# A change to a kernel

A Trainium2 kernel in raw Bass. Each change is traced through the code before it is run; then its result is given, and at the end why.

## The inputs

From the reference program:

~~~python
kernel_name = 'mk_recurrent_d2_jaxref_r8_b607f4'
~~~

The reference program's inputs, by name, type and shape:

~~~text
L0_attn_x: float32 [8, 512, 128]
L0_attn_w_qkv: float32 [128, 384]
L0_attn_b_qkv: float32 [384]
L0_attn_w_proj: float32 [128, 128]
L0_attn_b_proj: float32 [128]
L0_ffn_router_w: float32 [128, 8]
L0_ffn_w1: float32 [8, 128, 352]
L0_ffn_v1: float32 [8, 128, 352]
L0_ffn_w2: float32 [8, 352, 128]
L0_ffn_bias: float32 [128]
L1_attn_Wq: float32 [128, 128]
L1_attn_Wk: float32 [128, 128]
L1_attn_Wv: float32 [128, 128]
L1_attn_Wc: float32 [128, 128]
L1_attn_Ltri: float32 [16, 8, 8]
L1_ffn_Wr: float32 [128, 8]
L1_ffn_br: float32 [8]
L1_ffn_Wi: float32 [8, 128, 512]
L1_ffn_bi: float32 [8, 512]
L1_ffn_Wg: float32 [8, 128, 512]
L1_ffn_bg: float32 [8, 512]
L1_ffn_Wo: float32 [8, 512, 128]
L1_ffn_bo: float32 [8, 128]
L1_ffn_gamma: float32 [8, 128]
L1_ffn_beta: float32 [8, 128]
~~~

## The kernel

This version passes the check below. Parts that the changes do not touch are left out, as marked.

~~~python
from contextlib import ExitStack
import concourse.bass as bass
from concourse import mybir
F32 = mybir.dt.float32
F32R = mybir.dt.float32r
BF16 = mybir.dt.bfloat16
I32 = mybir.dt.int32
U32 = mybir.dt.uint32
ALU = mybir.AluOpType
ACT = mybir.ActivationFunctionType
AX = mybir.AxisListType.X
P = 128
EXPERTS = 8
SEQS = 8
SEQ = 512
QT = SEQ // P
TOK_TILES = SEQS * QT
# ... lines 18 to 25 stand in the diff
def build(nc, x, w_qkv, b_qkv, w_proj, b_proj, router_w, w1, v1, w2, ffn_bias,
          Wq, Wk, Wv, Wc, Ltri, Wr, br, Wi, bi, Wg, bg, Wo, bo, gamma, beta, out):
    D = x.shape[2]
    F0 = w1.shape[2]
    F1 = Wi.shape[2]
    SCALE = float(HD) ** -0.5
    CH = [[(0, 128), (128, 128), (256, F0 - 256)], [(c * 128, 128) for c in range(F1 // 128)]]
    DX = D + 2
    slots_x = [nc.dram_tensor(f"slots_x{L}", [TILES * TILE, DX], F32, kind="Internal").ap() for L in range(2)]
    TOKENS, TOKEN_ROW = SEQS * SEQ, TILES * TILE
# ... lines 36 to 38 left out
    q_halves = nc.dram_tensor("q_halves", [SEQS, HEADS, 32, SEQ], F32, kind="Internal").ap()
    k_halves = nc.dram_tensor("k_halves", [SEQS, HEADS, 32, SEQ], F32, kind="Internal").ap()
    ctx = ExitStack()
    with ctx:
        def sb(name, shape, dt=F32):
            return ctx.enter_context(nc.sbuf_tensor(name, shape, dt))
        def sem(name):
            return ctx.enter_context(nc.semaphore(name))
        ps = ctx.enter_context(nc.psum_tensor("ps", [P, 8, 512], F32))
        xres = sb("xres", [P, TOK_TILES, D])
        xn = sb("xn", [P, TOK_TILES, DX])
        attn = sb("attn", [P, TOK_TILES, D])
        xT_hi = sb("xT_hi", [P, SEQS, SEQ], F32R)
        xT_lo = sb("xT_lo", [P, SEQS, SEQ], F32R)
        ident = sb("ident", [P, P])
        before = sb("before", [P, P], BF16)
        ones_b = sb("ones_b", [P, 1], BF16)
        before64 = sb("before64", [CHOICES, CHOICES])
        ones64 = sb("ones64", [CHOICES, P])
# ... lines 58 to 64 stand in the diff
        one_row = sb("one_row", [1, P])
        cols = sb("cols", [P, 3])
        kmask = sb("kmask", [P, 4])
        krows = sb("krows", [P, 1])
        bproj_bc = sb("bproj_bc", [P, D])
        fbias_bc = sb("fbias_bc", [P, D])
        br_bc = sb("br_bc", [P, EXPERTS])
        bqkv_row = sb("bqkv_row", [1, 3 * D])
# ... lines 73 to 97 left out
        top = sb("top", [P, TOK_TILES, 2])
        pick = sb("pick", [P, TOK_TILES, EXPERTS])
        kmax = sb("kmax", [P, TOK_TILES])
        lmax = sb("lmax", [P, TOK_TILES])
        hot = sb("hot", [P, TOK_TILES, 2, EXPERTS])
        hot_b = sb("hot_b", [P, TOK_TILES, 2, EXPERTS], BF16)
        wsel = sb("wsel", [P, TOK_TILES, 2])
# ... lines 105 to 110 stand in the diff
        posw = sb("posw", [P, CHOICES, EXPERTS])
        posf = sb("posf", [P, CHOICES])
        pos = sb("pos", [P, CHOICES], U32)
        ecmp = sb("ecmp", [1, TILES, EXPERTS - 1])
        eidf = sb("eidf", [1, TILES])
        eid = sb("eid", [1, TILES], I32)
        tree = sb("tree", [P, CHOICES, 6])
        rden = sb("rden", [P, QT, 4])
# ... lines 119 to 133 stand in the diff
            def take(*shape, dt=F32):
                count[0] += 1
                return space.enter_context(nc.sbuf_tensor(f"stage{len(stages)}_{count[0]}", [P, *shape], dt)
                                           )[tuple([slice(None)] * (1 + len(shape)))]
            stages.append(space)
            return take, lambda *shape: take(*shape, dt=F32R)
        stages = []
        take, take_r = stage()
        NZ = TILES * TILE // P
        SLOT_PARTS = [(a, min(a + 12, NZ)) for a in range(0, NZ, 12)]
        N_SLOT = 16 * len(SLOT_PARTS)
        LOADS_AT, LOADS = 12 * SEQ, 8 * F1 + 14 * D + 8 * DX
        zeros = take(NZ, DX)
        stages[-1].close()
        take, take_r = stage()
        probs = take(2, 4, SEQ)
        vT = take(SEQ)
        o_sb = take(SEQ)
        onorm = take(QT, D)
        onT = take(SEQ)
        raw = take(2, F1)
        raw_halves = take_r(2, 2, F1)
        take(NZ * DX - 18 * SEQ)
        Hi = take_r(2, SEQ)
        Lo = take_r(2, SEQ)
        vaug = take(2, QT, HEADS, 32)
        Ks = take_r(GROUPS, SEQ)
        Qs = take_r(GROUPS, SEQ)
        stages[-1].close()
        take, take_r = stage()
        stages[-1].close()
        take, take_r = stage()
        xs = take_r(4, 2, P)
        qkv = take(4, 3, D)
        qT = take(4, P)
        state = take(8, D)
        y1 = take(4, D)
        y1T = take(2, P)
        take(LOADS_AT + LOADS - 38 * P)
        kv = take(4, HEADS, HD, HD)
        qkv_sum = take(HEADS, HD, HD)
        stages[-1].close()
        take, take_r = stage()
        gT_hi = take_r(2, TILE)
        gT_lo = take_r(2, TILE)
# ... lines 179 to 192 stand in the diff
        yg = take(4, 2, QT, D)
        zg = take(2, QT, D)
        sg = take(2, QT, D)
        stages[-1].close()
        ld_x = [sem(f"ld_x{n}") for n in range(3)]
        ld_a = sem("ld_a")
        ld_b = sem("ld_b")
# ... lines 200 to 219 left out
        gT_mm, ghi_set, glo_set = two("gT_mm"), two("ghi_set"), two("glo_set")
        gate_mm, up_mm, act_set = two("gate_mm"), two("up_mm"), two("act_set")
        h_set, down_mm, y_read = two("h_set"), two("down_mm"), two("y_read")
        xb_set, y_set = sem("xb_set"), (None, sem("y_set1"))
        est_chain, evar_set, erstd_set, xhat_set = (
            sem("est_chain"), sem("evar_set"), sem("erstd_set"), sem("xhat_set"))
        rows_go = sem("rows_go")
        shift_set = sem("shift_set")
        y_stored = [[sem(f"y_stored{L}{r}") for r in range(2)] for L in range(2)]
        gathered = [sem(f"gathered{n}") for n in range(4)]
        z_ready, silu_set, x_set = two("z_ready"), two("silu_set"), two("x_set")
        rows_weighted, gated_set = sem("rows_weighted"), sem("gated_set")
# ... lines 232 to 251 left out
        def spread(ap, axis, shape):
            return ap.unsqueeze(axis).to_broadcast(shape)
# ... lines 254 to 257 left out
        def split3(pe, out_ap, w_hi_ap, w_lo_ap, x_hi_ap, x_lo_ap, start=True, stop=True):
            pe.matmul(out_ap, w_hi_ap, x_hi_ap, start=start, stop=False)
            pe.matmul(out_ap, w_hi_ap, x_lo_ap, start=False, stop=False)
            return pe.matmul(out_ap, w_lo_ap, x_hi_ap, start=False, stop=stop)
# ... lines 262 to 280 left out
        def load_output(eng, b, n):
            at = TOKEN_ROW + n * TOKENS + b * SEQ
            eng.dma_start(yg[:, b % 4, n, :, :], token_y[at:at + SEQ, :].rearrange("(t p) d -> p t d", p=P)
# ... lines 284 to 286 left out
        def outer_product(eng, s):
            four = [P, HEADS, HD, HD]
            by_head = qkv[:, s % 4, :, :].rearrange("p n (h r) -> p n h r", r=HD)
            return eng.tensor_tensor(kv[:, s % 4, :, :, :], spread(by_head[:, 1, :, :], 2, four),
                                     spread(by_head[:, 2, :, :], 3, four), ALU.mult)
# ... lines 292 to 311 left out
        def _(sp):
# ... lines 313 to 372 left out
            def expert_loads(L, first=False):
# ... lines 374 to 378 left out
                def load_up(i, r, e=None):
                    e = expert_of(i) if e is None else e
                    sp.dma_start(wu[:, r, :, 0:2 * F].bitcast(F32),
                                 halves_w[L][bass.ds(e, 1), :, :, :].rearrange("a p h n -> (a p) h n")
                                 ).then_inc(up_in[L][r], 16)
                def load_x(i, r, e=None):
                    sp.dma_start(xg[:, r, :, :].rearrange("p k d -> p (k d)"),
                                 slots_x[L][bass.ds(i * TILE, TILE), :].rearrange("(p k) d -> p (k d)", p=P)
# ... lines 387 to 389 left out
                def load_bo(r, e):
                    sp.dma_start(bo_row[:, r, :], bo[bass.ds(e, 1), :].to_broadcast([P, D])).then_inc(xg_in[1][r], 16)
                def load_down(i, r, e=None):
                    e = expert_of(i) if e is None else e
                    wd = down[bass.ds(e, 1), :, :].rearrange("a f n -> (a f) n")
                    if L == 0:
                        sp.dma_start(wdn[:, r, 0:2, :],
                                     wd[0:2 * P, :].rearrange("(c p) n -> p c n", p=P)).then_inc(dn_in[L][r], 16)
                        sp.dma_start(wdn[0:F - 2 * P, r, 2, :], wd[2 * P:F, :]).then_inc(dn_in[L][r], 16)
                    else:
                        sp.dma_start(wdn[:, r, :, :],
# ... lines 401 to 426 left out
                def refill(i, r, down=True):
# ... lines 428 to 434 left out
                    if L == 1:
                        sp.wait_ge(xb_set, i + 1)
# ... lines 437 to 445 left out
                    refill(k * 2, 0)
                    refill(k * 2 + 1, 1)
                refill(TILES - 3, 0)
                sp.wait_ge(down_mm[L], (TILES - 2) * nch)
                load_down(TILES - 1, 0)
                if L == 1:
                    sp.wait_ge(y_set[1], TILES - 2)
# ... lines 453 to 459 stand in the diff
                    load_output(sp, b, 0)
            def store_out(b):
                sp.wait_ge(x_set[1], b + 1)
                sp.dma_start(out[b, :, :].rearrange("(t p) d -> p t d", p=P),
                             xres[:, QT * b:QT * (b + 1), :]).then_inc(stored, 16)
            expert_loads(0, first=True)
            expert_loads(0)
# ... lines 467 to 487 left out
        def _(pool):
# ... lines 489 to 497 left out
            fill(half[:, :], -0.5)
# ... lines 499 to 501 left out
            def keep(ap, pattern, base, mult, op=ALU.is_ge, fill_with=0.0):
                pool.affine_select(out=ap, in_=ap, compare_op=op, fill=fill_with, base=base,
                                   pattern=pattern, channel_multiplier=mult).then_inc(pool_con, 1)
            keep(ident[:, :], [[-1, P]], 0, 1, ALU.not_equal, 1.0)
            keep(before[:, :], [[1, P]], -1, -1)
            keep(before64[:, :], [[1, CHOICES]], -1, -1)
            keep(causal[:, :], [[1, P]], 0, -1)
# ... lines 509 to 515 stand in the diff
            keep(kmask[:, :], [[-32, 4]], -24, 1)
            pool.wait_ge(pool_con, 19)
            keep(kmask[:, :], [[32, 4]], 25, -1)
            def clear(n):
                a, b = SLOT_PARTS[n]
                pool.memset(zeros[:, a:b, :], 0.0).then_inc(zero_set, 1)
            clear(0)
            def empty_slots():
                pool.wait_ge(halves_out, 96)
                pool.wait_ge(zero_set, len(SLOT_PARTS))
                pool.iota(zeros[:, :, D:D + 1], [[1, NZ], [0, 1]], base=0, channel_multiplier=NZ,
# ... lines 527 to 531 left out
            def copy_slots():
                for n, (a, b) in enumerate(SLOT_PARTS):
                    pool.wait_ge(slots_zero, N_SLOT + 16 * n)
                    pool.dma_start(slots_x[1].rearrange("(p a) d -> p (a d)", p=P)[:, a * DX:b * DX],
                                   slots_x[0].rearrange("(p a) d -> p (a d)", p=P)[:, a * DX:b * DX]
                                   ).then_inc(slots_zero, 16)
            links = [26]
            def link(ins):
                ins.then_inc(pool_con, 1)
                links[0] += 1
                pool.wait_ge(pool_con, links[0])
            def routing():
# ... lines 544 to 546 left out
                pool.tensor_tensor(carry[:, :, :], spread(before64[:, :], 2, C3), spread(tot[:, :], 1, C3),
                                   ALU.mult).then_inc(carry_set[0], 1)
                pool.wait_ge(hot_set[0], 2)
                link(pool.tensor_tensor(posw[:, :, :], posw[:, :, :], spread(off[:, :], 1, W3), ALU.add))
                link(pool.tensor_tensor(posw[:, :, :], posw[:, :, :],
                                        hot[:, :, :, :].rearrange("p t k e -> p (t k) e"), ALU.mult))
                link(pool.tensor_tensor(tree[:, :, 0:4], posw[:, :, 0:4], posw[:, :, 4:8], ALU.add))
                link(pool.tensor_tensor(tree[:, :, 4:6], tree[:, :, 0:2], tree[:, :, 2:4], ALU.add))
                link(pool.tensor_tensor(posf[:, :], tree[:, :, 4], tree[:, :, 5], ALU.add))
# ... lines 556 to 558 left out
            def diagonal_weights():
                pool.wait_ge(ld_b, 16 * N_B)
                pool.tensor_copy(ldiag[:, :, :], spread(ltri[:, :], 1, [P, HEADS, HD])).then_inc(pool_con, 1)
# ... lines 562 to 598 left out
            def token_root(L, b):
                t = slice(b * QT, (b + 1) * QT)
                pool.wait_ge(veps_set[L], b + 1)
                pool.tensor_tensor(rstd[:, t], veps[:, t], half[:, t], ALU.pow).then_inc(rstd_set[L], 1)
# ... lines 603 to 606 left out
            def norm_and_scatter(L):
# ... lines 608 to 613 left out
                for n in range(2):
# ... lines 615 to 617 left out
                    pool.iota(xn[:, :, D:D + 1], [[P, TOK_TILES], [0, 1]], base=TOKEN_ROW + n * TOKENS, channel_multiplier=1,
                              allow_small_or_imprecise_dtypes=True).then_inc(row_set, 1)
                    pool.wait_ge(pos_set[L], 1)
                    pool.tensor_copy(xn[:, :, D + 1:DX], wsel[:, :, n:n + 1]).then_inc(row_set, 1)
# ... lines 622 to 631 left out
                            piece = n * (TOK_TILES // 2) + t // 2
                            if piece >= 5:
                                pool.wait_ge(onorm_set, piece - 4)
                            split_piece(piece)
            def experts(L):
                def add_bias(i, r, k):
                    pool.wait_ge(xg_in[L][r], (k + 1) * 32)
# ... lines 639 to 662 stand in the diff
                            out=token_y, out_offset=bass.IndirectOffsetOnAxis(ap=ids_now[:, r, q:q + 1], axis=0),
                            in_=ysb[:, r, q, :], in_offset=None).then_inc(y_stored[L][r], 16)
                if L == 0:
                    def rows(i, r):
                        rows_of_tile(i, r)
                        scatter(i, r)
                    rows(0, 0)
                    for i in (2, 3):
                        rows(i - 1, 1 - i % 2)
                    for k in range(2, TILES // 2):
                        for r in range(2):
                            rows(k * 2 + r - 1, 1 - r)
# ... lines 675 to 681 stand in the diff
                    add_bias(i, r, k)
                    rows = not (isinstance(i, int) and i < 2)
                    if rows:
                        rows_of_tile(i - 2, r)
# ... lines 686 to 692 stand in the diff
                for k in range(2, TILES // 2):
                    for r in range(2):
                        tile(k * 2 + r, r, k)
                tile(TILES - 1, 0, TILES // 2)
                rows_of_tile(TILES - 2, 1)
# ... lines 698 to 705 stand in the diff
                if b + 1 < len(SLOT_PARTS):
                    clear(b + 1)
            diagonal_weights()
            empty_slots()
            pool.memset(vaug[:, :, :, :, HD:HD + 1], 1.0).then_inc(vaug_const, 1)
            routing()
            norm_and_scatter(0)
# ... lines 713 to 721 left out
        def _(pe):
# ... lines 723 to 781 left out
            def totals(L, bank):
                pe.wait_ge(hot_set[L], 1)
                for e in range(EXPERTS):
                    mm = pe.matmul(ps[0:CHOICES, bank, e:e + 1],
# ... lines 786 to 788 left out
            def positions(L, bank, col, pbank):
                pe.wait_ge(carry_set[L], 2 - L)
                pe.matmul(ps[:, bank, col:col + EXPERTS], ones64[:, :], tot[:, :], start=True, stop=True)
# ... lines 792 to 797 left out
            def attend(u, g, b, now):
                v, g2 = u + 2, (g + 2) % GROUPS
                for t in range(4):
# ... lines 801 to 862 left out
                    if t == 2:
# ... lines 864 to 872 left out
                        if g == 3 and now.load:
# ... lines 874 to 878 left out
                            split3(pe, ps[:, 6, :], wq_hi[:, 2, :], wq_lo[:, 2, :], seq_of(xT_hi, b + 1),
# ... lines 880 to 898 left out
            def project(which, b, bank):
                split3(pe, ps[:, bank, :], wq_hi[:, which, :], wq_lo[:, which, :],
# ... lines 901 to 906 left out
                mm.then_inc(pv_mm, 1)
            def experts(L):
                F = (F0, F1)[L]
                nch = len(CH[L])
                last = nch - 1
                def turn(i, r, k):
                    pe.wait_ge(xg_in[L][r], (k + 1) * (16, 32)[L])
# ... lines 914 to 920 stand in the diff
                    n, par = i * nch + f, (r * nch + f) % 2
                    at, M = CH[L][f]
                    if f == 0:
                        pe.wait_ge(ghi_set[L], i + 1)
                        pe.wait_ge(glo_set[L], i + 1)
                        pe.wait_ge(up_in[L][r], (k + 1) * 16)
                    for bank, col, done, free in ((1, 0, gate_mm, act_set), (2, F, up_mm, (h_set, act_set)[L])):
# ... lines 928 to 934 stand in the diff
                    M = CH[L][f][1]
                    pe.wait_ge(h_set[L], n + 1)
                    if f == 0:
# ... lines 938 to 946 stand in the diff
                    for f in range(nch):
                        if f < last:
                            up(i, r, f + 1, k, fresh=fresh and r == 0 and f + 1 < 2)
                        elif more:
                            up(i + 1, 1 - r, 0, k + r)
                        if f == 0 and more:
                            turn(i + 1, 1 - r, k + r)
# ... lines 954 to 962 left out
            def chunk(m, s, k, now):
                if now(3):
# ... lines 965 to 969 left out
                    bank = ps[:, 4, 0:3 * D]
                    pe.matmul(bank, xs[:, r, 0, :], w[0], start=True, stop=False)
                    pe.matmul(bank, xs[:, r, 0, :], w[1], start=False, stop=False)
                    pe.matmul(bank, xs[:, r, 1, :], w[0], start=False, stop=True).then_inc(qkv_mm, 1)
# ... lines 974 to 1029 left out
        def _(act):
            ident_f, copy_f = ACT.Identity, ACT.Copy
            def high_tokens(L, b):
                act.wait_ge(tp_done[L], b + 1)
                act.activation(xT_hi[:, b, :], ps[:, turned_bank(L, b), :], copy_f).then_inc(xhi_set[L], 1)
# ... lines 1035 to 1037 left out
            def high_half(b, o, bank):
# ... lines 1039 to 1041 left out
                act.activation(Hi[:, 1 - o, :], ps[:, bank, :], ident_f, bias=cols[:, 1 - o:2 - o]).then_inc(hi_set, 1)
            def attend(u, g, b, now):
                for t in range(4):
                    for j in range(4):
                        i = t * 4 + j
                        if now.main:
# ... lines 1048 to 1050 left out
                            act.activation(probs[:, t % 2, j, :], ps[:, 2 + bank_of(i), :], ACT.Exp,
                                           scale=SCALE).then_inc(exp_set, 1)
                        if isinstance(u, int) and u == -1 and (t, j) == (0, 3):
                            act.wait_ge(tot_mm[0], 1)
                            act.activation(tot[:, :], ps[0:CHOICES, 2, 0:EXPERTS], copy_f).then_inc(carry_set[0], 1)
                        if isinstance(u, int) and u == -1 and (t, j) == (1, 3):
                            act.wait_ge(pos_mm[0], 1)
                            act.activation(off[:, :], ps[:, 3, 0:EXPERTS], copy_f)
                            act.activation(posw[:, :, :].rearrange("p c e -> p (c e)"), ps[:, 4, :], copy_f
                                           ).then_inc(e_set[0], 1)
                        if (t, j) == (0, 3) and now.tail:
                            act.wait_ge(pv_mm, u * 4)
                            act.activation(o_sb, ps[:, 5, :], copy_f).then_inc(o_read, 1)
                        if (t, j) == (0, 3) and now.low:
# ... lines 1065 to 1067 left out
                            act.activation(m_hi[:, (g + 1) % 2, :], ps[0:16, 6, 0:P], copy_f).then_inc(mhi_set, 1)
# ... lines 1069 to 1073 left out
                        if (t, j) == (2, 3) and g == 0 and now.tail:
                            act.wait_ge(onT_mm, b)
                            act.activation(onT, ps[:, 6, :], copy_f).then_inc(onT_set, 1)
                        if (t, j) == (3, 3) and now.next:
                            high_half(b + 2, 1, 6)
                        if (t, j) == (3, 3) and g == 3 and now.load:
                            act.wait_ge(vtp_mm, b + 2)
                            act.activation(vaug[:, now.load_even, :, :, 0:HD],
                                           ps[:, 6, :].rearrange("p (t h r) -> p t h r", t=QT, r=HD),
                                           copy_f).then_inc(vaug_set, 1)
            def experts(L):
# ... lines 1085 to 1091 stand in the diff
                        if L == 1 and f == 0:
                            act.wait_ge(dn_in[L][r], (k + 1) * 16 * NDN[L])
                        if not (first and r == 0 and f < 2):
# ... lines 1095 to 1113 stand in the diff
                        act.activation(ysb[:, r, q, :], ysb[:, r, q, :], copy_f, scale=wnow[:, r, q:q + 1]
                                       ).then_inc(rows_weighted, 1)
                high_rows(0, 0)
                tile(0, 0, 0, first=True)
                tile(1, 1, 0, first=True)
                for k in range(1, TILES // 2):
                    tile(k * 2, 0, k)
# ... lines 1121 to 1127 stand in the diff
                    if now(-1):
                        act.wait_ge(weigh_set, m)
                    act.activation(qkv[:, (s + 3) % 4, :, :].rearrange("p n d -> p (n d)"),
                                   ps[:, 4, 0:3 * D], copy_f).then_inc(qkv_set, 1)
                if now(-3):
                    b, c = chunk_of(s - 3, k)
                    t = b * QT + c
                    act.wait_ge(out1_mm, m - 2)
                    act.activation(attn[:, t, :] if isinstance(t, int) else
                                   attn[:, bass.ds(t, 1), :].rearrange("p a d -> p (a d)"),
                                   ps[:, 5, P:2 * P], copy_f).then_inc(attn1_set, 1)
                if now(1):
# ... lines 1140 to 1142 left out
                    act.activation(qT[:, (s + 1) % 4, :], ps[:, 5, 0:P], copy_f).then_inc(qT_set, 1)
                if now(-2):
# ... lines 1145 to 1147 left out
                    act.activation(y1T[:, s % 2, :], ps[:, 6, 0:P], copy_f).then_inc(y1T_set, 1)
            def normed(L, b):
                act.wait_ge(shift_set, L * SEQS + b + 1)
                if L == 1:
                    act.wait_ge(scattered[0], 16 * CHOICES)
                for t in range(b * QT, (b + 1) * QT):
                    ins = act.activation(xn[:, t, 0:D], xres[:, t, :], ident_f, scale=rstd[:, t:t + 1],
                                         bias=shift[:, t:t + 1])
# ... lines 1156 to 1162 stand in the diff
                r = b % 2
                act.wait_ge(z_ready[L], b + 1)
                if b + 4 < SEQS:
                    load_output(act, b + 4, 1)
                if b >= 2:
                    act.wait_ge(x_set[L], b - 1)
                act.activation(sg[:, r, :, :], zg[:, r, :, :], ACT.Silu).then_inc(silu_set[L], 1)
            for b in range(SEQS + 1):
# ... lines 1171 to 1174 left out
                if b < GROUPS:
                    act.activation(Ks[:, b, :], krows[:, :].to_broadcast([P, SEQ]), copy_f).then_inc(ks_const, 1)
# ... lines 1177 to 1188 left out
            act.activation(rden[:, 0, 0:1], half[:, 0:1], ACT.Silu)
# ... lines 1190 to 1204 left out
            act.activation(rden[:, 0, 0:1], half[:, 0:1], ACT.Silu)
# ... lines 1206 to 1208 left out
        def _(dve):
            links = [0]
            def link(ins):
                ins.then_inc(dve_chain, 1)
                links[0] += 1
                dve.wait_ge(dve_chain, links[0])
# ... lines 1215 to 1240 left out
            def statistics(L, b):
# ... lines 1242 to 1249 left out
                dve.tensor_scalar(veps[:, t], mv[:, t, 1], EPS_LN, None, ALU.add).then_inc(veps_set[L], 1)
# ... lines 1251 to 1261 left out
            def sums(L):
                dve.wait_ge(logit_mm[L], SEQS)
                dve.wait_ge(pool_con, 19)
                link(dve.tensor_reduce(logits[:, :, :], ps[:, 2, :].rearrange("p (t n e) -> p t e n", n=2, e=EXPERTS),
                                       AX, ALU.add))
                if L == 1:
                    link(dve.tensor_tensor(logits[:, :, :], logits[:, :, :], spread(br_bc[:, :], 1, S3), ALU.add))
                link(dve.tensor_reduce(lmax[:, :], logits[:, :, :], AX, ALU.max))
                dve.tensor_tensor(logits[:, :, :], logits[:, :, :], spread(lmax[:, :], 2, S3),
                                  ALU.subtract).then_inc(z_set[L], 1)
            def first_candidates(L):
                dve.wait_ge(z_set[L], 1)
                link(dve.scalar_tensor_tensor(pick[:, :, :], logits[:, :, :], 0.0, spread(key8[:, :], 1, S3),
                                              ALU.is_ge, ALU.mult))
            def second_candidates():
                link(dve.tensor_reduce(top[:, :, 1], elog[:, :, :], AX, ALU.max))
                link(dve.tensor_tensor(pick[:, :, :], elog[:, :, :], spread(top[:, :, 1], 2, S3), ALU.is_ge))
                link(dve.tensor_tensor(pick[:, :, :], pick[:, :, :], spread(key8[:, :], 1, S3), ALU.mult))
            def choice(k):
                link(dve.tensor_reduce(kmax[:, :], pick[:, :, :], AX, ALU.max))
                link(dve.tensor_tensor(hot[:, :, k, :], pick[:, :, :], spread(kmax[:, :], 2, S3), ALU.is_equal))
            def first_out(L):
                dve.wait_ge(e_set[L], 1)
                if L == 0:
                    link(dve.tensor_reduce(esum[:, :], elog[:, :, :], AX, ALU.add))
                link(dve.scalar_tensor_tensor(elog[:, :, :], hot[:, :, 0, :], -2.0, elog[:, :, :], ALU.mult, ALU.add))
            def choice_weights(L):
                dve.tensor_copy(hot_b[:, :, :, :], hot[:, :, :, :]).then_inc(hot_set[L], 1)
                if L == 1:
                    link(dve.tensor_scalar(esum[:, :], top[:, :, 1], 1.0, None, ALU.add))
# ... lines 1292 to 1301 left out
            def choices_between(t, j):
# ... lines 1303 to 1307 left out
                if (t, j) == (1, 1):
                    first_out(0)
                if (t, j) == (1, 3):
                    second_candidates()
                if (t, j) == (2, 2):
                    choice(1)
                if (t, j) == (3, 1):
# ... lines 1315 to 1322 stand in the diff
            def tile_experts():
                N3 = [1, TILES, EXPERTS - 1]
                link(dve.tensor_tensor(ecmp[:, :, :], spread(first[0:1, 1:EXPERTS], 1, N3),
                                       spread(tile_no[:, :], 2, N3), ALU.is_le))
                return dve.tensor_reduce(eidf[:, :], ecmp[:, :, :], AX, ALU.add)
            def routing(L):
                choices(L)
# ... lines 1330 to 1332 left out
                dve.tensor_tensor(carry[:, :, :], spread(before64[:, :], 2, C3), spread(tot[:, :], 1, C3),
# ... lines 1334 to 1336 left out
                link(dve.tensor_copy(off[:, :], ps[:, 6, EXPERTS:2 * EXPERTS]))
                first_tiles()
                W3 = [P, CHOICES, EXPERTS]
                link(dve.tensor_tensor(posw[:, :, :], ps[:, 0, :].rearrange("p (c e) -> p c e", e=EXPERTS),
                                       spread(off[:, :], 1, W3), ALU.add))
                link(dve.tensor_tensor(posw[:, :, :], posw[:, :, :],
                                       hot[:, :, :, :].rearrange("p t k e -> p (t k) e"), ALU.mult))
                link(dve.tensor_reduce(posf[:, :], posw[:, :, :], AX, ALU.add))
# ... lines 1345 to 1349 left out
            def low_half(b, o, bank):
                dve.wait_ge(hi_set, b * 2 + (o + 1))
                dve.scalar_tensor_tensor(Lo[:, 1 - o, :], ps[:, bank, :], cols[:, 1 - o:2 - o],
                                         Hi[:, 1 - o, :].bitcast(F32), ALU.add, ALU.subtract).then_inc(lo_set, 1)
            def attend(u, g, b, now):
                gt, v = (g + 3) % GROUPS, u + 2
                for t in range(4):
                    for j in range(4):
                        i = t * 4 + j
                        if now.max:
                            dve.wait_ge(s_mm, v * 16 + (i + 1))
                            at = max_head(j) * 4 + t
                            dve.tensor_reduce(nmax[:, g % 2, at:at + 1], ps[:, (0, 1, 7)[bank_of(i)], :], AX, ALU.max,
# ... lines 1363 to 1381 left out
                        if (t, j) == (1, 3) and now.tail:
# ... lines 1383 to 1385 left out
                            dve.wait_ge(rden_set, u)
                            dve.tensor_tensor(onorm[:, :, 32 * gt:32 * gt + 32].rearrange("p q (j r) -> p q j r", j=4),
                                              turned[:, :, :, 0:HD], spread(rden[:, :, :], 3, [P, QT, 4, HD]),
                                              ALU.mult).then_inc(onorm_set, 1)
                        if (t, j) == (3, 3) and g == 0 and now.tail:
                            dve.wait_ge(out_mm, b)
                            dve.tensor_tensor(rows_of(attn, b - 1), ps[:, 6, :].rearrange("p (q d) -> p q d", q=QT),
# ... lines 1393 to 1398 stand in the diff
                    if not (isinstance(i, int) and i < 2):
                        dve.wait_ge(y_read[L], i - 1)
                    dve.tensor_copy(wrow[:, r, :], xg[:, r, :, D + 1])
# ... lines 1402 to 1450 stand in the diff
                def normalize(i, r, k):
                    y = res[:, r, :, :]
# ... lines 1453 to 1460 stand in the diff
                def tile(i, r, k, first=False, last=False):
                    for f in range(nch):
                        n, par, M = i * nch + f, (r * nch + f) % 2, CH[L][f][1]
                        dve.wait_ge(act_set[L], n + 1)
                        if not (first and r == 0 and f < 2):
# ... lines 1466 to 1472 stand in the diff
                                                     ALU.add, ALU.mult).then_inc(h_set[L], 1)
                        if L == 0 and f == 0 and not (first and r == 0):
                            weighted(i - 1, 1 - r, k - 1 + r)
                        if f == 1 and not last:
                            low_rows(i + 1, 1 - r)
                        if L == 1 and not (first and r == 0):
                            endings = ((residual,), (variance,), (center,), (normalize,))
                            if last:
# ... lines 1481 to 1489 left out
                tile(TILES - 1, 0, TILES // 2, last=True)
                if L == 0:
                    weighted(TILES - 1, 0, TILES // 2)
# ... lines 1493 to 1495 left out
            def chunk(m, s, k, now):
# ... lines 1497 to 1508 left out
                if now(0):
# ... lines 1510 to 1512 left out
                    bank = 2 * (s % 2)
                    sums = ps[:, bank:bank + 2, :].rearrange("p n (h e d) -> p (n h) e d", e=HD, d=HD)
                    q = qkv[:, s % 4, 0, :].rearrange("p (h d) -> p h d", d=HD)
                    dve.tensor_tensor(qkv_sum, sums, spread(q, 2, [P, HEADS, HD, HD]), ALU.mult
# ... lines 1517 to 1527 left out
                    dve.tensor_reduce(y1[:, s % 4, :].rearrange("p (h e) -> p h e", e=HD), qkv_sum, AX, ALU.add
                                      ).then_inc(y1_set, 1)
            def combine(L):
                def weigh(b):
# ... lines 1532 to 1535 left out
                    dve.tensor_tensor(zg[:, r, :, :], yg[:, b % 4, 0, :, :], yg[:, b % 4, 1, :, :], ALU.add
# ... lines 1537 to 1545 left out
                def add(b):
# ... lines 1547 to 1549 left out
                    ins = dve.tensor_tensor(rows_of(xres, b), rows_of(xres, b), sg[:, r, :, :], ALU.add)
                    ins.then_inc(x_set[L], 1)
                if L == 1:
                    for b in range(SEQS + 2):
                        if b < SEQS:
                            weigh(b)
                        if b >= 2:
                            add(b - 2)
# ... lines 1558 to 1560 left out
                for b in range(SEQS + 3):
# ... lines 1562 to 1565 left out
                    if 1 <= b < SEQS + 1:
                        if b == 1:
                            product(0)
                        add(b - 1)
# ... lines 1570 to 1575 left out
            dve.tensor_reduce(krows[:, :], kmask[:, :], AX, ALU.add).then_inc(setup_ev, 1)
# ... lines 1577 to 1622 left out
~~~

## The check

Each version is built for the chip and then run in the instruction-level simulator with its race detector on. The run must end, and the outputs must be finite and agree with the reference within bounds. A version can fail by a data race, a semaphore race, a deadlock, NaN or inf, wrong values, a read of memory that it has not written, or a refusal by the build. The simulator fills memory that was never written with NaN and refuses most reads of bytes that still belong to an earlier tile.

## Change 1, to the kernel above

~~~diff
--- before.py
+++ after.py
@@ -18,8 +18,10 @@
 HEADS = 16
 HD = 8
 GROUPS = 4
-TILE = 512
-TILES = 23
+TILE = 384
+TILES = 29
+KT = TILE // P
+FULL = -(-SEQS * SEQ // TILE)
 CHOICES = 2 * TOK_TILES
 EPS_LN = 1e-5
 EPS_EXPERT = 1e-12
@@ -58,7 +60,7 @@
         causal = sb("causal", [P, P])
         head_block = sb("head_block", [P, HEADS, HD])
         key8 = sb("key8", [P, EXPERTS])
-        thr = sb("thr", [P, EXPERTS])
+        thr = sb("thr", [P, FULL])
         before8 = sb("before8", [P, EXPERTS, EXPERTS])
         tile_no = sb("tile_no", [1, TILES])
         half = sb("half", [P, TOK_TILES])
@@ -105,6 +107,7 @@
         tot = sb("tot", [CHOICES, EXPERTS])
         carry = sb("carry", [CHOICES, CHOICES, EXPERTS])
         cmp8 = sb("cmp8", [P, EXPERTS, EXPERTS])
+        over = sb("over", [P, EXPERTS, FULL])
         ntile = sb("ntile", [P, EXPERTS])
         first = sb("first", [P, EXPERTS])
         off = sb("off", [P, EXPERTS])
@@ -119,15 +122,15 @@
         nmax = sb("nmax", [P, 2, 16])
         m_hi = sb("m_hi", [16, 2, P], F32R)
         m_lo = sb("m_lo", [16, 2, P], F32R)
-        ids = sb("ids", [P, TILES, 4], U32)
-        ids_now = sb("ids_now", [P, 2, 4], U32)
-        wrow = sb("wrow", [P, 2, 4])
-        wnow = sb("wnow", [P, 2, 4])
+        ids = sb("ids", [P, TILES, KT], U32)
+        ids_now = sb("ids_now", [P, 2, KT], U32)
+        wrow = sb("wrow", [P, 2, KT])
+        wnow = sb("wnow", [P, 2, KT])
         ebcol = sb("ebcol", [P, 2, 8])
-        estats = sb("estats", [P, 4, 6])
-        eagg = sb("eagg", [P, 5, 4])
-        emean = sb("emean", [P, 4])
-        everstd = sb("everstd", [P, 2, 4])
+        estats = sb("estats", [P, KT, 6])
+        eagg = sb("eagg", [P, 5, KT])
+        emean = sb("emean", [P, KT])
+        everstd = sb("everstd", [P, 2, KT])
         def stage():
             space = ExitStack()
             count = [0]
@@ -179,14 +182,16 @@
         gact = take(2, TILE)
         gsig = take(2, TILE)
         hT = take(2, TILE)
-        xb = take(2, 4, D)
+        take(5120 - 10 * TILE)
+        xb = take(2, KT, D)
+        take(1024 - 2 * KT * D)
         wu = take_r(2, 2, 2 * F1)
         wdn = take(2, 4, D)
-        xg = take(2, 4, DX)
+        xg = take(2, KT, DX)
         bo_row = take(2, D)
         vecs = take(2, 2, D)
-        ysb = take(2, 4, D)
-        res = take(2, 4, D)
+        ysb = take(2, KT, D)
+        res = take(2, KT, D)
         stages[-1].close()
         take, take_r = stage()
         take(LOADS_AT)
@@ -453,7 +458,7 @@
                     load_vecs(TILES - 1, 0)
             def load_outputs(L):
                 for r in range(2):
-                    sp.wait_ge(y_stored[L][r], 64 * ((TILES + 1 - r) // 2))
+                    sp.wait_ge(y_stored[L][r], 16 * KT * ((TILES + 1 - r) // 2))
                 for b in range(SEQS):
                     if b >= 4:
                         sp.wait_ge(z_ready[L], b - 3)
@@ -509,7 +514,7 @@
             keep(before8[:, :, :], [[1, EXPERTS], [-1, EXPERTS]], -1, 0)
             pool.iota(key8[:, :], [[-1, EXPERTS]], base=EXPERTS, channel_multiplier=0,
                       allow_small_or_imprecise_dtypes=True).then_inc(pool_con, 1)
-            pool.iota(thr[:, :], [[TILE, EXPERTS]], base=0, channel_multiplier=0,
+            pool.iota(thr[:, :], [[TILE, FULL]], base=0, channel_multiplier=0,
                       allow_small_or_imprecise_dtypes=True).then_inc(pool_con, 1)
             pool.iota(tile_no[:, :], [[1, TILES]], base=0, channel_multiplier=0,
                       allow_small_or_imprecise_dtypes=True).then_inc(pool_con, 1)
@@ -639,24 +644,24 @@
                     if not (isinstance(i, int) and i < 2):
                         pool.wait_ge(y_read[L], i - 1)
                     pool.tensor_tensor(xb[:, r, :, :], xg[:, r, :, 0:D],
-                                       spread(bo_row[:, r, :], 1, [P, 4, D]), ALU.add).then_inc(xb_set, 1)
+                                       spread(bo_row[:, r, :], 1, [P, KT, D]), ALU.add).then_inc(xb_set, 1)
                 def root(i, r):
                     pool.wait_ge(evar_set, i + 1)
-                    pool.tensor_tensor(everstd[:, r, :], everstd[:, r, :], half[:, 0:4], ALU.pow
+                    pool.tensor_tensor(everstd[:, r, :], everstd[:, r, :], half[:, 0:KT], ALU.pow
                                        ).then_inc(erstd_set, 1)
                 def rows_of_tile(i, r):
                     pool.wait_ge(ids_set[L], i + 1)
                     if not (isinstance(i, int) and i < 2):
-                        pool.wait_ge(y_stored[L][r], (i - r) * 32)
+                        pool.wait_ge(y_stored[L][r], (i - r) * (8 * KT))
                     pool.tensor_copy(ids_now[:, r, :], ids[:, i, :] if isinstance(i, int) else
                                      ids[:, bass.ds(i, 1), :].rearrange("p a q -> p (a q)")).then_inc(ids_now_set[L], 1)
-                def scatter(i, r, part=range(4)):
+                def scatter(i, r, part=range(KT)):
                     if 0 in part:
                         pool.wait_ge(ids_now_set[L], i + 1)
                     if L == 0:
                         pool.wait_ge(y_read[0], i + 1)
                     else:
-                        pool.wait_ge(rows_weighted, i * 4 + (part[-1] + 1))
+                        pool.wait_ge(rows_weighted, i * KT + (part[-1] + 1))
                     pool.sem_inc(rows_go, 1)
                     for q in part:
                         pool.indirect_dma_start(
@@ -675,7 +680,7 @@
                     rows_of_tile(TILES - 2, 1)
                     scatter(TILES - 2, 1, range(2))
                     rows_of_tile(TILES - 1, 0)
-                    scatter(TILES - 2, 1, range(2, 4))
+                    scatter(TILES - 2, 1, range(2, KT))
                     scatter(TILES - 1, 0)
                     return
                 def tile(i, r, k):
@@ -686,7 +691,7 @@
                         scatter(i - 2, r, range(2))
                     root(i - 1, 1 - r)
                     if rows:
-                        scatter(i - 2, r, range(2, 4))
+                        scatter(i - 2, r, range(2, KT))
                 add_bias(0, 0, 0)
                 for i in range(1, 4):
                     tile(i, i % 2, i // 2)
@@ -698,8 +703,8 @@
                 scatter(TILES - 2, 1, range(2))
                 rows_of_tile(TILES - 1, 0)
                 root(TILES - 1, 0)
-                scatter(TILES - 2, 1, range(2, 4))
-                for q in range(4):
+                scatter(TILES - 2, 1, range(2, KT))
+                for q in range(KT):
                     scatter(TILES - 1, 0, (q,))
             for b in range(SEQS):
                 token_root(0, b)
@@ -914,7 +919,7 @@
                     if not (isinstance(i, int) and i == 0):
                         pe.wait_ge(ghi_set[L], i)
                         pe.wait_ge(glo_set[L], i)
-                    for q in range(4):
+                    for q in range(KT):
                         mm = pe.transpose(ps[:, 0, q * P:(q + 1) * P], xg[:, r, q, 0:D], ident[:, :])
                     mm.then_inc(gT_mm[L], 1)
                 def up(i, r, f, k, fresh=False):
@@ -928,7 +933,7 @@
                         if not fresh:
                             pe.wait_ge(free[L], n - 1)
                         c = slice(col + at, col + at + M)
-                        split3(pe, ps[0:M, bank + 2 * par, :], wu[:, r, 0, c], wu[:, r, 1, c],
+                        split3(pe, ps[0:M, bank + 2 * par, 0:TILE], wu[:, r, 0, c], wu[:, r, 1, c],
                                gT_hi[:, r, :], gT_lo[:, r, :]).then_inc(done[L], 1)
                 def down(i, r, f, k, fresh=False):
                     n, par = i * nch + f, (r * nch + f) % 2
@@ -938,9 +943,9 @@
                         pe.wait_ge(dn_in[L][r], (k + 1) * 16 * NDN[L])
                         if not fresh:
                             pe.wait_ge(y_read[L], i - 1)
-                    for q in range(4):
+                    for q in range(KT):
                         mm = pe.matmul(ps[:, 5 + r, q * P:(q + 1) * P], hT[0:M, par, q * P:(q + 1) * P],
-                                       wdn[0:M, r, f, :], start=(f == 0 and q == 0), stop=(f == last and q == 3),
+                                       wdn[0:M, r, f, :], start=(f == 0 and q == 0), stop=(f == last and q == KT - 1),
                                        skip_group_check=True)
                     mm.then_inc(down_mm[L], 1)
                 def tile(i, r, k, fresh=False, more=True):
@@ -1085,7 +1090,7 @@
                 nch = len(CH[L])
                 def high_rows(i, r):
                     act.wait_ge(gT_mm[L], i + 1)
-                    act.activation(gT_hi[:, r, :], ps[:, 0, :], copy_f).then_inc(ghi_set[L], 1)
+                    act.activation(gT_hi[:, r, :], ps[:, 0, 0:TILE], copy_f).then_inc(ghi_set[L], 1)
                 def tile(i, r, k, first=False, last=False):
                     for f in range(nch):
                         n, par, M = i * nch + f, (r * nch + f) % 2, CH[L][f][1]
@@ -1095,19 +1100,19 @@
                             act.wait_ge(h_set[L], n - 1)
                         act.wait_ge(gate_mm[L], n + 1)
                         if L == 0:
-                            act.activation(gact[0:M, par, :], ps[0:M, 1 + 2 * par, :], ACT.Gelu).then_inc(act_set[L], 1)
+                            act.activation(gact[0:M, par, :], ps[0:M, 1 + 2 * par, 0:TILE], ACT.Gelu).then_inc(act_set[L], 1)
                         else:
-                            act.activation(gact[:, par, :], ps[:, 1 + 2 * par, :], ACT.Gelu,
+                            act.activation(gact[:, par, :], ps[:, 1 + 2 * par, 0:TILE], ACT.Gelu,
                                            bias=ebcol[:, r, f:f + 1])
                             act.wait_ge(up_mm[L], n + 1)
-                            act.activation(gsig[:, par, :], ps[:, 2 + 2 * par, :], ACT.Tanh, scale=0.5,
+                            act.activation(gsig[:, par, :], ps[:, 2 + 2 * par, 0:TILE], ACT.Tanh, scale=0.5,
                                            bias=ebcol[:, r, 4 + f:5 + f]).then_inc(act_set[L], 1)
                         if f == 1 and not last:
                             high_rows(i + 1, 1 - r)
                         if L == 1 and f < 2 and not first:
-                            weighted(i - 2, r, (2 * f, 2 * f + 1))
+                            weighted(i - 2, r, range(2 * f, min(2 * f + 2, KT)))
                         if L == 1 and last and f == 3:
-                            weighted(i - 1, 1 - r, range(4))
+                            weighted(i - 1, 1 - r, range(KT))
                 def weighted(i, r, part):
                     act.wait_ge(y_set[1], i + 1)
                     for q in part:
@@ -1121,7 +1126,7 @@
                     tile(k * 2 + 1, 1, k)
                 tile(TILES - 1, 0, TILES // 2, last=True)
                 if L == 1:
-                    weighted(TILES - 1, 0, range(4))
+                    weighted(TILES - 1, 0, range(KT))
             def chunk(m, s, k, now):
                 if now(3):
                     act.wait_ge(qkv_mm, m + 4)
@@ -1156,7 +1161,7 @@
                 ins.then_inc(xn_set[L], 1)
             def first_outputs(L):
                 for r in range(2):
-                    act.wait_ge(y_stored[L][r], 64 * ((TILES + 1 - r) // 2))
+                    act.wait_ge(y_stored[L][r], 16 * KT * ((TILES + 1 - r) // 2))
                 for b in range(4):
                     load_output(act, b, 1)
             def gate(L, b):
@@ -1315,8 +1320,9 @@
                     choice_weights(0)
             def first_tiles():
                 E3 = [P, EXPERTS, EXPERTS]
-                link(dve.tensor_tensor(cmp8[:, :, :], spread(off[:, :], 2, E3), spread(thr[:, :], 1, E3), ALU.is_gt))
-                link(dve.tensor_reduce(ntile[:, :], cmp8[:, :, :], AX, ALU.add))
+                O3 = [P, EXPERTS, FULL]
+                link(dve.tensor_tensor(over[:, :, :], spread(off[:, :], 2, O3), spread(thr[:, :], 1, O3), ALU.is_gt))
+                link(dve.tensor_reduce(ntile[:, :], over[:, :, :], AX, ALU.add))
                 link(dve.tensor_tensor(cmp8[:, :, :], before8[:, :, :], spread(ntile[:, :], 1, E3), ALU.mult))
                 link(dve.tensor_reduce(first[:, :], cmp8[:, :, :], AX, ALU.add))
                 link(dve.tensor_scalar(off[:, :], first[:, :], float(TILE), None, ALU.mult))
@@ -1393,6 +1399,7 @@
                                               spread(bproj_bc[:, :], 1, [P, QT, D]), ALU.add).then_inc(attn_set, 1)
             def experts(L):
                 nch = len(CH[L])
+                CHAIN = KT + 6
                 def low_rows(i, r):
                     dve.wait_ge(gT_mm[L], i + 1)
                     dve.wait_ge(ghi_set[L], i + 1)
@@ -1402,49 +1409,49 @@
                     dve.tensor_copy(ids[:, i, :] if isinstance(i, int) else
                                     ids[:, bass.ds(i, 1), :].rearrange("p a q -> p (a q)"),
                                     xg[:, r, :, D]).then_inc(ids_set[L], 1)
-                    dve.tensor_tensor(gT_lo[:, r, :], ps[:, 0, :], gT_hi[:, r, :].bitcast(F32),
+                    dve.tensor_tensor(gT_lo[:, r, :], ps[:, 0, 0:TILE], gT_hi[:, r, :].bitcast(F32),
                                       ALU.subtract).then_inc(glo_set[L], 1)
                 def weighted(i, r, k):
                     dve.wait_ge(down_mm[L], (i + 1) * nch)
                     dve.wait_ge(ids_set[L], i + 1)
                     if not (isinstance(i, int) and i < 2):
-                        dve.wait_ge(y_stored[L][r], (i - r) * 32)
-                    for q in range(4):
+                        dve.wait_ge(y_stored[L][r], (i - r) * (8 * KT))
+                    for q in range(KT):
                         ins = dve.scalar_tensor_tensor(ysb[:, r, q, :], ps[:, 5 + r, q * P:(q + 1) * P],
                                                        wrow[:, r, q:q + 1], fbias_bc[:, :], ALU.mult, ALU.add)
                     ins.then_inc(y_read[L], 1)
                 def residual(i, r, k):
                     dve.wait_ge(ids_set[1], i + 1)
                     if not (isinstance(i, int) and i < 2):
-                        dve.wait_ge(rows_weighted, (i - 1) * 4)
+                        dve.wait_ge(rows_weighted, (i - 1) * KT)
                     dve.tensor_copy(wnow[:, r, :], wrow[:, r, :])
                     dve.wait_ge(down_mm[L], (i + 1) * nch)
                     dve.wait_ge(xb_set, i + 1)
-                    dve.scalar_tensor_tensor(res[:, r, :, :].rearrange("p q d -> p (q d)"), ps[:, 5 + r, :], 0.5,
+                    dve.scalar_tensor_tensor(res[:, r, :, :].rearrange("p q d -> p (q d)"), ps[:, 5 + r, 0:TILE], 0.5,
                                              xb[:, r, :, :].rearrange("p q d -> p (q d)"), ALU.mult, ALU.add
                                              ).then_inc(y_read[L], 1)
                     dve.wait_ge(y_read[L], i + 1)
-                    for q in range(4):
+                    for q in range(KT):
                         dve.bn_stats(estats[:, q, :], res[:, r, q, :]).then_inc(est_chain, 1)
                 def variance(i, r, k):
                     even, odd = estats[:, :, 0:3], estats[:, :, 3:6]
-                    dve.wait_ge(est_chain, i * 10 + 4)
+                    dve.wait_ge(est_chain, i * CHAIN + KT)
                     dve.tensor_tensor(eagg[:, 0, :], even[:, :, 1], odd[:, :, 1], ALU.add).then_inc(est_chain, 1)
                     dve.tensor_tensor(eagg[:, 1, :], even[:, :, 1], odd[:, :, 1], ALU.subtract).then_inc(est_chain, 1)
                     dve.tensor_tensor(eagg[:, 2, :], even[:, :, 2], odd[:, :, 2], ALU.add).then_inc(est_chain, 1)
-                    dve.wait_ge(est_chain, i * 10 + 7)
+                    dve.wait_ge(est_chain, i * CHAIN + KT + 3)
                     dve.tensor_scalar(emean[:, :], eagg[:, 0, :], 0.5, None, ALU.mult).then_inc(est_chain, 1)
                     dve.tensor_tensor(eagg[:, 3, :], eagg[:, 1, :], eagg[:, 1, :], ALU.mult).then_inc(est_chain, 1)
                     dve.tensor_scalar(eagg[:, 4, :], eagg[:, 2, :], 1.0 / D, EPS_EXPERT, ALU.mult, ALU.add
                                       ).then_inc(est_chain, 1)
-                    dve.wait_ge(est_chain, i * 10 + 10)
+                    dve.wait_ge(est_chain, i * CHAIN + KT + 6)
                     dve.scalar_tensor_tensor(everstd[:, r, :], eagg[:, 3, :], 0.25, eagg[:, 4, :],
                                              ALU.mult, ALU.add).then_inc(evar_set, 1)
                 def center(i, r, k):
                     y = res[:, r, :, :]
                     dve.wait_ge(vec_in[r], (k + 1) * 32)
-                    dve.wait_ge(est_chain, i * 10 + 10)
-                    for q in range(4):
+                    dve.wait_ge(est_chain, i * CHAIN + KT + 6)
+                    for q in range(KT):
                         ins = dve.scalar_tensor_tensor(y[:, q, :], y[:, q, :], emean[:, q:q + 1], vecs[:, r, 0, :],
                                                        ALU.subtract, ALU.mult)
                     ins.then_inc(xhat_set, 1)
@@ -1453,8 +1460,8 @@
                     dve.wait_ge(erstd_set, i + 1)
                     dve.wait_ge(xhat_set, i + 1)
                     if not (isinstance(i, int) and i < 2):
-                        dve.wait_ge(y_stored[L][r], (i - r) * 32)
-                    for q in range(4):
+                        dve.wait_ge(y_stored[L][r], (i - r) * (8 * KT))
+                    for q in range(KT):
                         ins = dve.scalar_tensor_tensor(ysb[:, r, q, :], y[:, q, :], everstd[:, r, q:q + 1], vecs[:, r, 1, :],
                                                        ALU.mult, ALU.add)
                     ins.then_inc(y_set[L], 1)
@@ -1466,7 +1473,7 @@
                             dve.wait_ge(down_mm[L], n - 1)
                         if L == 0:
                             dve.wait_ge(up_mm[L], n + 1)
-                            dve.tensor_tensor(hT[0:M, par, :], ps[0:M, 2 + 2 * par, :], gact[0:M, par, :],
+                            dve.tensor_tensor(hT[0:M, par, :], ps[0:M, 2 + 2 * par, 0:TILE], gact[0:M, par, :],
                                               ALU.mult).then_inc(h_set[L], 1)
                         else:
                             dve.scalar_tensor_tensor(hT[:, par, :], gsig[:, par, :], 1.0, gact[:, par, :],
~~~

### Trace

1. The diff, in order.
- Constants: TILE 512→384, TILES 23→29, new KT=3, FULL=11.
- `thr` becomes [P,11]; new `over` [P,8,11].
- `ids`, `ids_now`, `wrow`, `wnow`, `estats`, `eagg`, `emean`, `everstd` narrow from 4 to KT.
- Expert stage: two pads added; `xb`, `xg`, `ysb`, `res` shrink.
- SP and ACT: final `y_stored` waits use 16*KT.
- Pool: `thr` iota, bias, root, row-id copy, scatter, split parts, last loop.
- PE: transposes, gate/up width, down loop and stop flag.
- ACT: PSUM reads cut to 0:TILE, `weighted` ranges.
- DVE: `first_tiles`, `weighted`, `residual`, `variance`, `center`, `normalize`, hT.

2. Are 29 tiles enough? There are 4096 tokens with two distinct choices, so 8192 rows over 8 experts. The largest sum of ceilings is 8 + floor(8184/384) = 8+21 = 29. The old constant was 8 + floor(8184/512) = 23, by the same rule. One expert receives at most 4096 rows. `thr` holds 0,384,…,3840; a count of 4096 exceeds all 11, giving ceil(4096/384)=11. A count of 384 exceeds only 0, giving 1. The table is long enough.

3. Does `first_tiles` read written bytes? `thr` is filled by the Pool iota with pattern `[[TILE, FULL]]`, all 11 columns, incrementing `pool_con`; `sums` waits `pool_con` 19. `over` is written whole, linked, then reduced over its last axis into [P,8]. `cmp8` is next written whole by the `before8` product before its reduction. `off` becomes first*384, which matches the tile stride. The operands are ordinary SBUF fp32 on Vector, broadcast to [P,8,11] both ways.

4. Slot tables. NZ = 29*384/128 = 87. `SLOT_PARTS` is 0,12,…,72,(84,87): eight parts, as with 92. N_SLOT stays 128 and the interleaved `clear(b+1)` reaches parts 1..7. TOKEN_ROW = 11136 and the dummy ids come from base 0 with multiplier 87, so they run over 0..11135, below the token rows. `load_x` views 384 rows as (128,3), giving [P,390], equal to `xg[:, r]`.

5. Overlay addresses in floats, with D=128, DX=130, F1=512. The expert work buffers take 3840, pad 1280, xb 768, pad 256: total 6144 = LOADS_AT. Then wu 6144–10240, wdn –11264, xg –12044, bo_row 12048–12304, vecs –12816, ysb –13584, res –14352. LOADS still counts 8*DX, so kv starts at 13072, above the loaded buffers' end at 12816. Chunk buffers end at 4864. Prefetches into the loaded region therefore miss both.

6. Attention overlay: is anything newly on top of a live buffer? Hi starts at or just past NZ*DX: 11960 before, 11312 now. zeros end at or just before it. wdn ends at 11264, still within the pad. xg[0] was 11264–11784, wholly in the pad; now it is 11264–11654 and meets Hi from 11312. xg[1] met Hi before (11784–12304) and meets it now. A single wait before both tile loads would cover both; the waits in front of the first `load_x` are left out, so this stays a residual possibility and no finding.

7. Combine overlay: yg 6144–10240, zg –11264, sg –12288. bo_row formerly began at 12304, clear of sg; now it starts at 12048 and overlaps. At layer 1, `add_bias` reads bo_row, `residual` waits `xb_set`, then y_set, rows_weighted and y_stored lead to combine, so that order closes. At layer 0, a layer-1 bo load uses an expert index of a routing that follows combine(0), while wu, which already overlays yg, needs the same protection. The exact wait is unprinted. vecs at 12304 misses sg.

8. Semaphores of the stored rows. Each tile adds 16*3=48 to `y_stored[L][r]`. Tile 2, r=0 waits 2*24=48: tile 0 complete. Tile 15, r=1 waits 14*24=336 = seven odd tiles 1..13. Tile 28 waits 672 = fourteen even tiles. Final waits: r=0 48*15=720, r=1 48*14=672; even tiles 0..28 number 15, odd 14. Each threshold is the full sum of every DMA issued by then, and the next one on that slot is issued only after the Vector engine has passed this wait, which meets the warning in the Trainium skill's DMA page about two DMAs in flight sharing a semaphore.

9. Split scatter. range(2) then range(2,3): part[-1]=2, so the wait is i*3+3. ACT increments `rows_weighted` per row: at f=0 range(0,2), at f=1 range(2,min(4,3)) = one row; 3 per tile. At the last tile f=3 does tile 27 in full, then tile 28. Pool's last loop waits 85, 86, 87; the total is 29*3=87. `residual` waits (i-1)*3: for tile 2 that is 3, tile 0's rows. No deadlock appears here.

10. `est_chain`: 3 bn_stats, 3 sums, 3 derived = 9 = CHAIN. Tile 0 waits 3, 6, 9; tile 28 waits 255, 258, 261. `evar_set` takes the last instruction separately. The `center` wait equals the tile's total.

11. Tile parity. TILES//2=14; pairs 4..27, then tile 28 on r=0. On Pool at L=0: rows 0,1,2, then 3..26, then 27 and 28, scattered as two parts plus whole. SP's tail `refill(TILES - 3, 0)` is tile 26, even; `load_down(TILES - 1, 0)` is 28. The parity logic carries over because 29 is odd.

12. PSUM. Transposes fill bank 0 columns 0:384; ACT and DVE read exactly 0:TILE. Gate and up write [M,384] with a 384-wide moving operand and are read at 384. Down writes three blocks: start on the first clears the bank's written-bits, and the other two columns find clear bits and overwrite, which the Trainium skill's PSUM page describes. Each later f accumulates. `stop` falls on q=2. No reader touches columns 384:512 in expert code. Bank assignments and turn waits are unchanged.

13. Space: `over` adds 352 B, the thr, ecmp and eidf growth is under 250 B, while the attention stage loses 648 floats = 2592 B and the narrowed arrays shrink. No added pressure.

14. Weighing: counts, shapes and capacities agree. The riskiest new accesses are the first xg load against Hi, and bo_row against sg; for bo_row at layer 1 the line `dve.wait_ge(xb_set, i + 1)` closes it, and the layer-0 side depends on unprinted waits. A data race there is the main alternative; the printed lines forecast a pass.

Verdict before the run: it passes the check (chance of passing: 79 in 100).

### Result

The version passed the check. It also gave the right result on a Trainium2 chip.

## Why change 1 passed

A near version failed with a data race:

~~~text
RaceCondition: Single-core race (core 0)
WRITE(stage5_7) without proper synchronization with prior op READ(stage2_3) which is PE instruction #1927, but this WRITE is only synchronized with PE instructions through #1917. The current op is SDMA packets on HWDGE queue of SP (qSPDynamicHW) engines 0,1,2,3,4,5,6,7,8,9,10,11,12,13,14,15 (#290 on engine 0).
Prior Instruction I-8602 :  PE Matmult out=[dt.float32@ps_set+3072:[[4096, 128], [1, 128]]] in=[dt.float32@ident_set:[[128, 128], [1, 128]], dt.float32@stage2_3_set:[[512, 128], [1, 128]]] start_tensor_calc=True stop_tensor_calc=True is_transpose=True tile_size=(128, 128) tile_position=(0, 0) 
[cut]
~~~

From that version to this one:

~~~diff
--- before.py
+++ after.py
@@ -183,5 +183,7 @@
         gsig = take(2, TILE)
         hT = take(2, TILE)
+        take(5120 - 10 * TILE)
         xb = take(2, KT, D)
+        take(1024 - 2 * KT * D)
         wu = take_r(2, 2, 2 * F1)
         wdn = take(2, 4, D)
~~~

The shrunken expert tiles could most easily have pulled the prefetched weights down onto live attention buffers. In floats, `probs` fills 0–4096, `vT` ends at 4608, `o_sb` at 5120, `onorm` at 5632 and `onT` at 6144, which is `LOADS_AT`, 12*512.

With TILE 384, the five work buffers take 3840 and `xb` 768. The lines `take(5120 - 10 * TILE)` and `take(1024 - 2 * KT * D)` add 1280 and 256, so `wu` starts at 6144, as in the passing kernel, where 5120 and 1024 give that sum without pads.

The near version lacks both lines. There `wu` is the seventh buffer of its stage, `stage5_7`, starts at 4608, and its first slot (2048 floats) covers all of `o_sb`, `onorm` and `onT`. `stage2_3` is `o_sb`. The message names this pair: an SP load writes `stage5_7` while ordered with PE only through #1917, and the PE transpose #1927 (I-8602) reads `stage2_3`.

The deciding rule, from the message and the code, is that a load needs to be synchronized, here by a wait, with the last compute-engine reader of the bytes it overlays. The prefetch waits are left out. The message shows that they do not cover `o_sb`'s last transposes.

The trace in hindsight. The forecast was right. Step 5 decided it by adding the pads and placing `wu` at 6144 = `LOADS_AT`. It compared that only with the chunk stage, and no step set `wu` against `o_sb`, `onorm` or `onT`, the overlap that the pads prevent. Step 14 ranked `xg` on `Hi` and `bo_row` on `sg` highest instead. Both overlaps are real: `xg[0]` is 11264–11654 against `Hi` from 11312, and `bo_row` is 12048–12304 against `sg` up to 12288. Their ordering rested on left-out waits in steps 6 and 7. The pass settles both doubts for the simulator, and the chip gave the right result in its run.

To carry over. When tile buffers in a hand-overlaid SBUF stage shrink, recompute the start of every later buffer that is loaded early, and compare it with each buffer of the preceding stage whose last readers the prefetch does not wait for.
